# Two transformer layers with softmax and linear attention and routed expert networks

A Trainium2 kernel in Tile, and a series of changes to it. Each change is traced through the code, then its result is given.

Phase a runs low-rank softmax attention over eight batches in a software pipeline with the PE in manual order, then picks two of fourteen experts per token and scatters each normalised token into rows_in, one region of 8,448 rows per expert with 256 zero rows in front. Phase b turns the expert counts into 78 tiles of 256 rows, right-aligned on the last token of each region; fetch, stage, turn, hidden0 and output0 run them through six xr, three wt and two to three PSUM slots per tag and store tile j at row 256·j of rows_out. Phase c gathers the two expert results of each token by `found`, and runs causal linear attention and the second router; phase d runs eight dense experts while a bisection finds each expert's capacity threshold. Reads, writes and slot reuse between engines are ordered by tracked dependences; PE, DVE and SP keep code order inside phase b's expert loop.

## The inputs

The reference program's inputs, by name, type and shape:

~~~text
L0_attn_x: float32 [8, 1024, 128]
L0_attn_Wq: float32 [256, 128]
L0_attn_Wkv_down: float32 [64, 128]
L0_attn_Wk_up: float32 [256, 64]
L0_attn_Wv_up: float32 [256, 64]
L0_attn_Wo: float32 [128, 256]
L0_ffn_gate_w: float32 [14, 128]
L0_ffn_w1: float32 [14, 128, 256]
L0_ffn_b1: float32 [14, 256]
L0_ffn_w2: float32 [14, 256, 128]
L0_ffn_b2: float32 [14, 128]
L1_attn_Wq: float32 [128, 128]
L1_attn_Wk: float32 [128, 128]
L1_attn_Wv: float32 [128, 128]
L1_attn_Wo: float32 [128, 128]
L1_ffn_router_w: float32 [8, 128]
L1_ffn_W1: float32 [8, 128, 512]
L1_ffn_b1: float32 [8, 512]
L1_ffn_W2: float32 [8, 512, 128]
L1_ffn_b2: float32 [8, 128]
~~~

## The kernel

This version passes the check below.

~~~python
from contextlib import ExitStack
import concourse.bass as bass
import concourse.tile as tile
from concourse import mybir
from concourse._compat import with_exitstack
F32 = mybir.dt.float32
BF16 = mybir.dt.bfloat16
U32 = mybir.dt.uint32
AF = mybir.ActivationFunctionType
ALU = mybir.AluOpType
AX = mybir.AxisListType
PSUM = bass.MemoryType.PSUM
P = 128
NB = 8
T = 1024
D = 128
CPB = T // P
NCHUNK = NB * CPB
LN_EPS = 1e-5
HD0 = 32
SCALE0 = HD0 ** -0.5
R0 = 64
E0, F0 = 14, 256
K0 = F0 // P
CAP0 = NB * T
TW0 = 256
TI0 = TW0 // P
NT0 = 2 * NB * T // TW0 + E0
REG0 = TW0 + CAP0
ROWS0 = E0 * REG0 + TW0
B_W1, B_W2, B_B1, B_B2 = 0, F0, F0 + K0 * D, F0 + K0 * D + K0
B_END = B_B2 + D
H1, HD1 = 16, 8
VW = HD1 + 1
FEPS = 1e-6
E1, F1 = 8, 512
K1 = F1 // P
CAP1 = 1280
STEPS1 = 29
NOT_AN_EXPERT = 1000.0
BLK = 512
CPK = BLK // P
NBLK = NB * T // BLK
C_ID, C_CAUS, C_LOW, C_BD, C_HM, C_I14, C_I8, C_SCAN = 0, 128, 256, 384, 528, 532, 546, 554
C_E0 = 618
C_TW = C_E0 + E0 + 1
C_J = C_TW + CAP0 // TW0
C_END = C_J + NT0
@with_exitstack
def tile_two_layers(
    ctx: ExitStack,
    tc: tile.TileContext,
    x, wq, wkd, wku, wvu, wo0, gate, blob0,
    wq1, wkv1, wo1, router, w1b, b1b, w2b, b2b, consts, out,
):
    nc = tc.nc
    keep = ctx.enter_context(tc.tile_pool(name="keep", bufs=1))
    stat = ctx.enter_context(tc.tile_pool(name="stat", bufs=2))
    xs = []
    for b in range(NB):
        xb = keep.tile([P, CPB, D], F32, name=f"x{b}", tag=f"x{b}")
        xs.append(xb)
    nc.sync.dma_start(out=xs[0], in_=x[0].rearrange("(c p) d -> p c d", p=P))
    cst = keep.tile([P, C_END], F32, name="cst")
    nc.scalar.dma_start(out=cst, in_=consts)
    ident = cst[:, C_ID:C_ID + P]
    causal = cst[:, C_CAUS:C_CAUS + P]
    below = cst[:, C_LOW:C_LOW + P]
    blockdiag = cst[:, C_BD:C_BD + H1 * VW]
    headmask = cst[:, C_HM:C_HM + 4]
    scanmask = cst[:, C_SCAN:C_SCAN + NCHUNK]
    ones = keep.tile([P, P], F32, name="ones")
    nc.gpsimd.memset(ones, 1.0)
    mhalf = keep.tile([P, CPB], F32, name="mhalf")
    nc.gpsimd.memset(mhalf, -0.5)
    xT = [None] * NB
    mvs = [keep.tile([P, CPB, 2], F32, name=f"mv{b}", tag=f"mv{b}") for b in range(NB)]
    rstds = [keep.tile([P, CPB], F32, name=f"rs{b}", tag=f"rs{b}") for b in range(NB)]
    def ln_stats(b):
        st = stat.tile([P, CPB, 6], F32, name="bnst")
        for c in range(CPB):
            nc.vector.bn_stats(st[:, c, :], xs[b][:, c, :])
            nc.vector.bn_aggr(mvs[b][:, c, :], st[:, c, :])
        ve = stat.tile([P, CPB], F32, name="ve")
        nc.vector.tensor_scalar(ve, mvs[b][:, :, 1], LN_EPS, None, ALU.add)
        nc.gpsimd.tensor_tensor(rstds[b], ve, mhalf, ALU.pow)
    def ln_apply(dst, b, c):
        nc.vector.tensor_scalar(
            dst, xs[b][:, c, :], mvs[b][:, c, 0:1], rstds[b][:, c:c + 1], ALU.subtract, ALU.mult
        )
    def ln_pieces(b, work, psum, ptag):
        xn = []
        def first():
            ln_stats(b)
            xn.append(work.tile([P, CPB, D], F32, name="xn"))
        def half(h):
            tp = psum.tile([P, CPK, P], F32, name="tp", tag=ptag)
            for i in range(CPK):
                c = h * CPK + i
                ln_apply(xn[0][:, c, :], b, c)
                nc.tensor.transpose(tp[:, i, :], xn[0][:, c, :], ident)
            nc.vector.tensor_copy(xT[b][:, h * BLK:(h + 1) * BLK], tp.rearrange("p c t -> p (c t)"))
        return [first, lambda: half(0), lambda: half(1)]
    def probabilities(b, w_sb, ne, psum, ptag):
        lg = psum.tile([P, CPB, ne], F32, name="lg", tag=ptag)
        for c in range(CPB):
            nc.tensor.matmul(
                lg[:, c, :], lhsT=xT[b][:, c * P:(c + 1) * P], rhs=w_sb, start=True, stop=True
            )
        shape = [P, CPB, ne]
        mx = stat.tile([P, CPB], F32, name="mx")
        nc.vector.tensor_reduce(mx, lg, AX.X, ALU.max)
        pr = stat.tile(shape, F32, name="pr", tag=f"pr{ne}")
        nc.vector.tensor_tensor(pr, lg, mx.unsqueeze(2).to_broadcast(shape), ALU.subtract)
        nc.scalar.activation(pr, pr, AF.Exp)
        sm = stat.tile([P, CPB], F32, name="sm")
        nc.vector.tensor_reduce(sm, pr, AX.X, ALU.add)
        nc.vector.reciprocal(sm, sm)
        nc.vector.tensor_tensor(pr, pr, sm.unsqueeze(2).to_broadcast(shape), ALU.mult)
        return pr
    def first_of_largest(pr, ne, indices, oh, fi=None):
        shape = [P, CPB, ne]
        pm = stat.tile([P, CPB], F32, name="pm")
        nc.vector.tensor_reduce(pm, pr, AX.X, ALU.max)
        cand = stat.tile(shape, F32, name="cand", tag=f"cand{ne}")
        nc.vector.tensor_tensor(cand, pr, pm.unsqueeze(2).to_broadcast(shape), ALU.is_equal)
        nc.vector.scalar_tensor_tensor(
            cand, cand, -NOT_AN_EXPERT, indices.unsqueeze(1).to_broadcast(shape), ALU.mult, ALU.add
        )
        if fi is None:
            fi = stat.tile([P, CPB], F32, name="fi")
        nc.vector.tensor_reduce(fi, cand, AX.X, ALU.min)
        nc.vector.tensor_tensor(oh, cand, fi.unsqueeze(2).to_broadcast(shape), ALU.is_equal)
        return pm
    layer0 = ctx.enter_context(ExitStack())
    routes = layer0.enter_context(tc.tile_pool(name="routes", bufs=1))
    dram = ctx.enter_context(tc.tile_pool(name="dram", bufs=1, space=bass.MemoryType.DRAM))
    rows_in = dram.tile([ROWS0, D], F32, name="rows_in")
    rows_out = dram.tile([NT0 * TW0, D], F32, name="rows_out")
    chosen = routes.tile([P, 2, NB, CPB], F32, name="chosen")
    shares = routes.tile([P, 2, NB, CPB], F32, name="shares")
    ranks = routes.tile([P, 2, NB, CPB], F32, name="ranks")
    counts = routes.tile([P, E0], F32, name="counts")
    nc.gpsimd.memset(counts, 0.0)
    found = routes.tile([P, NB, 2, CPB], U32, name="found")
    layer0w = ctx.enter_context(ExitStack())
    blob = layer0w.enter_context(tc.tile_pool(name="blob", bufs=1)).tile([P, E0, B_END], F32, name="blob")
    with ExitStack() as ph:
        wts = ph.enter_context(tc.tile_pool(name="a_w", bufs=1))
        work = ph.enter_context(tc.tile_pool(name="a_work", bufs=2))
        stat0 = ph.enter_context(tc.tile_pool(name="a_stat", bufs=2))
        sc = ph.enter_context(tc.tile_pool(name="a_sc", bufs=6, space=PSUM))
        pvd = ph.enter_context(tc.tile_pool(name="a_pvd", bufs=1, space=PSUM))
        ph.enter_context(tc.manual_schedule(engines={mybir.EngineType.PE}))
        wkd_sb = wts.tile([P, R0], F32, name="wkd_sb")
        nc.scalar.dma_start(out=wkd_sb, in_=wkd)
        wku_sb = wts.tile([R0, 2 * P], F32, name="wku_sb")
        nc.scalar.dma_start(out=wku_sb, in_=wku)
        wq_sb = wts.tile([P, 2 * P], F32, name="wq_sb")
        nc.scalar.dma_start(out=wq_sb, in_=wq)
        wvu_sb = wts.tile([R0, 8 * HD0], F32, name="wvu_sb")
        nc.scalar.dma_start(out=wvu_sb, in_=wvu)
        wo0_sb = wts.tile([P, 2, D], F32, name="wo0_sb")
        nc.scalar.dma_start(out=wo0_sb, in_=wo0.rearrange("(g p) d -> p g d", p=P))
        gate_sb = wts.tile([P, E0], F32, name="gate_sb")
        nc.scalar.dma_start(out=gate_sb, in_=gate)
        ones_h = wts.tile([P, P], BF16, name="ones_h")
        nc.gpsimd.memset(ones_h, 1.0)
        for b in range(1, NB):
            nc.sync.dma_start(out=xs[b], in_=x[b].rearrange("(c p) d -> p c d", p=P))
        nc.sync.dma_start(out=blob, in_=blob0)
        nil = work.tile([P, TI0 * D], F32, name="nil", tag="nums")
        nc.gpsimd.memset(nil, 0.0)
        nc.gpsimd.dma_start(
            out=rows_in[:E0 * REG0, :].rearrange("(e r) d -> e r d", e=E0)[:, :TW0, :].rearrange(
                "e (p i) d -> p e (i d)", i=TI0
            ),
            in_=nil.unsqueeze(1).to_broadcast([P, E0, TI0 * D]),
        )
        nc.gpsimd.dma_start(
            out=rows_in[E0 * REG0:, :].rearrange("(p i) d -> p (i d)", i=TI0), in_=nil
        )
        kvls, vs, outs = {}, {}, {}
        qTs, kTs, nmps, nbs = {}, {}, {}, {}
        def bank(shape=(P, BLK), name="sc"):
            return sc.tile(list(shape), F32, name=name, tag="sc")
        def ln_pieces0(b, xn):
            def first():
                ln_stats(b)
                xT[b] = work.tile([P, T], F32, name="xT")
                xn.append(work.tile([P, CPB, D], F32, name="xn"))
                for c in range(CPB):
                    nc.gpsimd.tensor_scalar(
                        xn[0][:, c, :], xs[b][:, c, :], mvs[b][:, c, 0:1], rstds[b][:, c:c + 1],
                        ALU.subtract, ALU.mult,
                    )
            def half(h):
                tp = bank((P, CPK, P), "tp")
                for i in range(CPK):
                    nc.tensor.transpose(tp[:, i, :], xn[0][:, h * CPK + i, :], ident)
                nc.scalar.copy(xT[b][:, h * BLK:(h + 1) * BLK], tp.rearrange("p c t -> p (c t)"))
            return [first, lambda: half(0), lambda: half(1)]
        def prep_batch(b):
            kvls[b] = kvl = work.tile([R0, T], F32, name="kvl")
            vs[b] = v = work.tile([P, CPB, 8 * HD0], F32, name="v")
            outs[b] = work.tile([P, 2, T], F32, name="outT")
            def latent(h):
                ps = bank(name="lat")
                cols = slice(h * BLK, (h + 1) * BLK)
                nc.tensor.matmul(ps[:R0, :], lhsT=wkd_sb, rhs=xT[b][:, cols], start=True, stop=True)
                nc.scalar.copy(kvl[:, cols], ps[:R0, :])
            def values(c2):
                ps = bank((P, 2, 8 * HD0), "val")
                for i in range(2):
                    c = 2 * c2 + i
                    nc.tensor.matmul(
                        ps[:, i, :], lhsT=kvl[:, c * P:(c + 1) * P], rhs=wvu_sb, start=True, stop=True
                    )
                nc.scalar.copy(v[:, 2 * c2:2 * c2 + 2, :], ps)
            return (
                ln_pieces0(b, [])
                + [lambda h=h: latent(h) for h in range(2)]
                + [lambda c2=c2: values(c2) for c2 in range(CPB // 2)]
            )
        def prep_group(n):
            b, g = divmod(n, 2)
            qTs[n] = qT = work.tile([P, T], F32, name="qT", bufs=3)
            kTs[n] = kT = work.tile([P, T], F32, name="kT", bufs=3)
            nmps[n] = stat0.tile([P, 4, CPB, 2], F32, name="nmp")
            nbs[n] = work.tile([P, T], BF16, name="nb")
            def project(dst, w, src, h):
                cols = slice(h * BLK, (h + 1) * BLK)
                ps = bank(name="prj")
                nc.tensor.matmul(ps, lhsT=w[:, g * P:(g + 1) * P], rhs=src[b][:, cols], start=True, stop=True)
                nc.scalar.copy(dst[:, cols], ps)
            return [
                lambda dst=dst, w=w, src=src, h=h: project(dst, w, src, h)
                for h in range(2) for dst, w, src in ((qT, wq_sb, xT), (kT, wku_sb, kvls))
            ]
        def largest(n, qc, kb, hp):
            for h in (2 * hp, 2 * hp + 1):
                r = slice(32 * h, 32 * h + 32)
                ps = bank(name="big")
                nc.tensor.matmul(
                    ps, lhsT=qTs[n][r, qc * P:(qc + 1) * P], rhs=kTs[n][r, kb * BLK:(kb + 1) * BLK],
                    start=True, stop=True,
                )
                nc.vector.tensor_reduce(nmps[n][:, h, qc, kb:kb + 1], ps, AX.X, ALU.max, negate=True)
        def spread(n, qb):
            nm = stat0.tile([P, 4, CPK], F32, name="nm")
            nc.vector.tensor_reduce(nm, nmps[n][:, :, qb * CPK:(qb + 1) * CPK, :], AX.X, ALU.min)
            ps = bank(name="nmt")
            nc.tensor.transpose(ps[:4 * CPK, :P], nm.rearrange("p h c -> p (h c)"), ident)
            parts = [stat0.tile([4 * CPK, P], BF16, name=f"part{i}") for i in range(3)]
            rest = stat0.tile([4 * CPK, P], F32, name="rest_m")
            nc.vector.tensor_copy(parts[0], ps[:4 * CPK, :P])
            nc.vector.tensor_tensor(rest, ps[:4 * CPK, :P], parts[0], ALU.subtract)
            nc.vector.tensor_copy(parts[1], rest)
            nc.vector.tensor_tensor(parts[2], rest, parts[1], ALU.subtract)
            for i in range(3):
                for h in range(4):
                    row = 32 * h + i
                    nc.sync.dma_start(
                        out=nbs[n][row:row + 1, qb * BLK:(qb + 1) * BLK].rearrange("o (c t) -> o c t", c=CPK),
                        in_=parts[i][CPK * h:CPK * (h + 1), :],
                    )
        def scores(n, qb, kc, hp, e):
            cols = slice(qb * BLK, (qb + 1) * BLK)
            for h in (2 * hp, 2 * hp + 1):
                r = slice(32 * h, 32 * h + 32)
                r3 = slice(32 * h, 32 * h + 3)
                st = bank(name="st")
                nc.tensor.matmul(st, lhsT=ones_h[r3, :], rhs=nbs[n][r3, cols], start=True, stop=False)
                nc.tensor.matmul(
                    st, lhsT=kTs[n][r, kc * P:(kc + 1) * P], rhs=qTs[n][r, cols], start=False, stop=True
                )
                nc.scalar.activation(e[:, h, :], st, AF.Exp, scale=SCALE0)
        vds, tops = {}, []
        def weigh(n, qb, kc, e, den):
            b, g = divmod(n, 2)
            key = (n, qb, den)
            if kc == 0:
                vds[key] = pvd.tile([P, BLK], F32, name="den" if den else "num")
            for h in range(4):
                c0 = (4 * g + h) * HD0
                nc.tensor.matmul(
                    vds[key][32 * h:32 * h + 32, :],
                    lhsT=ones[:, :HD0] if den else vs[b][:, kc, c0:c0 + HD0], rhs=e[:, h, :],
                    start=kc == 0, stop=kc == CPB - 1,
                )
            if kc == CPB - 1:
                s = work.tile([P, BLK], F32, name="dens" if den else "nums")
                nc.scalar.copy(s, vds.pop(key))
                if den:
                    top = tops.pop()
                    def divide(i):
                        cols = slice(i * 64, (i + 1) * 64)
                        nc.vector.reciprocal(s[:, cols], s[:, cols])
                        nc.gpsimd.tensor_tensor(
                            outs[b][:, g, qb * BLK + i * 64:qb * BLK + (i + 1) * 64], top[:, cols], s[:, cols],
                            ALU.mult,
                        )
                    return [lambda i=i: divide(i) for i in range(BLK // 64)]
                tops.append(s)
            return []
        def finish_batch(b):
            def project(h):
                ps = bank((P, CPK, D), "op")
                for i in range(CPK):
                    c = h * CPK + i
                    for g in range(2):
                        nc.tensor.matmul(
                            ps[:, i, :], lhsT=outs[b][:, g, c * P:(c + 1) * P], rhs=wo0_sb[:, g, :],
                            start=g == 0, stop=g == 1,
                        )
                xv = xs[b][:, h * CPK:(h + 1) * CPK, :]
                nc.vector.tensor_tensor(xv, ps, xv, ALU.add)
            xn, picked = [], []
            def weights():
                pr = probabilities(b, gate_sb, E0, sc, "sc")
                shape = [P, CPB, E0]
                i14 = cst[:, C_I14:C_I14 + E0]
                oh1 = stat0.tile(shape, F32, name="oh1")
                oh2 = stat0.tile(shape, F32, name="oh2", bufs=1)
                picked.extend((oh1, oh2))
                p1 = first_of_largest(pr, E0, i14, oh1, chosen[:, 0, b, :])
                rest = stat0.tile(shape, F32, name="rest", bufs=1)
                nc.vector.scalar_tensor_tensor(rest, oh1, -2.0, pr, ALU.mult, ALU.add)
                p2 = first_of_largest(rest, E0, i14, oh2, chosen[:, 1, b, :])
                s = stat0.tile([P, CPB], F32, name="s12")
                nc.vector.tensor_tensor(s, p1, p2, ALU.add)
                nc.vector.tensor_scalar(s, s, 1e-10, None, ALU.max)
                nc.vector.reciprocal(s, s)
                for k, p in enumerate((p1, p2)):
                    nc.vector.tensor_tensor(shares[:, k, b, :], p, s, ALU.mult)
            def places():
                shape = [P, CPB, E0]
                flat = "p c e -> p (c e)"
                both = stat0.tile(shape, F32, name="rest", bufs=1)
                nc.vector.tensor_tensor(both, picked[0], picked[1], ALU.add)
                ahead = stat0.tile(shape, F32, name="ahead", bufs=1)
                nc.vector.tensor_copy(ahead[:, 0, :], counts)
                for c in range(CPB - 1):
                    nc.vector.tensor_tensor(ahead[:, c + 1, :], ahead[:, c, :], both[:, c, :], ALU.add)
                nc.vector.tensor_tensor(counts, ahead[:, CPB - 1, :], both[:, CPB - 1, :], ALU.add)
                ps = bank(shape, "rk")
                nc.tensor.matmul(
                    ps.rearrange(flat), lhsT=below, rhs=both.rearrange(flat), start=True, stop=False
                )
                nc.tensor.matmul(
                    ps.rearrange(flat), lhsT=ones, rhs=ahead.rearrange(flat), start=False, stop=True
                )
                at = stat0.tile([P, 2, CPB], U32, name="at")
                for k in range(2):
                    pick = stat0.tile(shape, F32, name="cand", tag=f"cand{E0}")
                    nc.vector.tensor_tensor(pick, ps, picked[k], ALU.mult)
                    nc.vector.tensor_reduce(ranks[:, k, b, :], pick, AX.X, ALU.add)
                    to = stat0.tile([P, CPB], F32, name="to")
                    nc.vector.scalar_tensor_tensor(
                        to, chosen[:, k, b, :], float(REG0), ranks[:, k, b, :], ALU.mult, ALU.add
                    )
                    nc.vector.tensor_scalar(at[:, k, :], to, float(TW0), None, ALU.add)
                for c in range(CPB):
                    for k in range(2):
                        ins = nc.gpsimd.indirect_dma_start(
                            out=rows_in, out_offset=bass.IndirectOffsetOnAxis(ap=at[:, k, c:c + 1], axis=0),
                            in_=xn[0][:, c, :], in_offset=None,
                        )
                        tc.declare_no_dep(ins.ins, group="rows_in", reason="rows are distinct")
                        tc.add_to_no_dep_group("rows_in", ins.ins)
            return [lambda: project(0), lambda: project(1)] + ln_pieces0(b, xn) + [weights, places]
        NG = 2 * NB
        HALF = [(qb, kc, hp) for qb in range(2) for kc in range(CPB) for hp in range(2)]
        def smax_step(n, u):
            qc, kb, hp = u // 4, (u // 2) % 2, u % 2
            largest(n, qc, kb, 1 - hp)
        for piece in prep_batch(0) + prep_group(0):
            piece()
        more = prep_group(1)
        for u in range(len(HALF)):
            smax_step(0, u)
            if u % 16 == 15:
                spread(0, u // 16)
            if u % 8 == 7:
                more[u // 8]()
        weighing, dividing = None, []
        for n in range(NG):
            b, g = divmod(n, 2)
            pieces = []
            if g == 0 and b + 1 < NB:
                pieces += prep_batch(b + 1)
                late_group = n + 2
            if g == 1 and b:
                pieces += finish_batch(b - 1)
            pieces = [(p,) for p in pieces]
            if n + 2 < NG:
                pieces.append(None)
            done, queue = 0, []
            for p in pieces:
                queue += prep_group(n + 2) if p is None else list(p)
            for u, (qb, kc, hp) in enumerate(HALF):
                if hp == 0:
                    e = work.tile([P, 4, BLK], F32, name="e", bufs=3)
                scores(n, qb, kc, hp, e)
                if n + 1 < NG:
                    smax_step(n + 1, u)
                    if u % 16 == 15:
                        spread(n + 1, u // 16)
                if weighing is not None:
                    dividing += weigh(*weighing, den=hp == 1)
                if dividing:
                    dividing.pop(0)()
                if hp == 1:
                    weighing = (n, qb, kc, e)
                upto = (u + 1) * len(queue) // len(HALF)
                for piece in queue[done:upto]:
                    piece()
                done = upto
        weigh(*weighing, den=False)
        for piece in weigh(*weighing, den=True):
            piece()
        for piece in finish_batch(NB - 1):
            piece()
    with ExitStack() as ph:
        tab = ph.enter_context(tc.tile_pool(name="b_tab", bufs=1))
        work = ph.enter_context(tc.tile_pool(name="b_work", bufs=2))
        px = ph.enter_context(tc.tile_pool(name="b_px", bufs=2, space=PSUM))
        ph_ps = ph.enter_context(tc.tile_pool(name="b_ph", bufs=3, space=PSUM))
        py_ps = ph.enter_context(tc.tile_pool(name="b_py", bufs=2, space=PSUM))
        pc = ph.enter_context(tc.tile_pool(name="b_pc", bufs=1, space=PSUM))
        tot = pc.tile([P, E0], F32, name="tot")
        nc.tensor.matmul(tot, lhsT=ones, rhs=counts, start=True, stop=True)
        per = CAP0 // TW0
        grid = tab.tile([P, E0, per], F32, name="grid")
        nc.vector.tensor_tensor(
            grid, tot.unsqueeze(2).to_broadcast([P, E0, per]),
            cst[:, C_TW:C_TW + per].unsqueeze(1).to_broadcast([P, E0, per]), ALU.is_gt,
        )
        tiles = tab.tile([P, E0], F32, name="tiles")
        nc.vector.tensor_reduce(tiles, grid, AX.X, ALU.add)
        base = tab.tile([P, E0], F32, name="base")
        upto = tab.tile([P, E0], F32, name="upto")
        nc.vector.tensor_tensor_scan(upto, ones[:, :E0], tiles, 0.0, ALU.mult, ALU.add)
        jshape = [1, NT0, E0]
        past = tab.tile(jshape, F32, name="past")
        nc.vector.tensor_tensor(
            past, upto[0:1].unsqueeze(1).to_broadcast(jshape),
            cst[0:1, C_J:C_J + NT0].unsqueeze(2).to_broadcast(jshape), ALU.is_le,
        )
        ej = tab.tile([1, NT0], F32, name="ej")
        nc.vector.tensor_reduce(ej, past, AX.X, ALU.add)
        nc.vector.tensor_scalar(ej, ej, float(E0 - 1), None, ALU.min)
        exp_j = tab.tile([1, NT0], mybir.dt.int32, name="exp_j")
        nc.vector.tensor_copy(exp_j, ej)
        lead = tab.tile([P, E0 + 1], F32, name="lead")
        nc.vector.scalar_tensor_tensor(base, upto, float(-TW0), tot, ALU.mult, ALU.add)
        nc.vector.tensor_copy(lead[:, E0:], cst[:, C_E0 + E0:C_E0 + E0 + 1])
        nc.vector.tensor_tensor(lead[:, :E0], base, cst[:, C_E0:C_E0 + E0], ALU.add)
        hop = tab.tile([P, E0], F32, name="hop")
        nc.vector.tensor_tensor(hop, lead[:, 1:], lead[:, :E0], ALU.subtract)
        nc.vector.tensor_tensor(past, past, hop[0:1].unsqueeze(1).to_broadcast(jshape), ALU.mult)
        rj = tab.tile([1, NT0], F32, name="rj")
        nc.vector.tensor_reduce(rj, past, AX.X, ALU.add)
        nc.vector.scalar_tensor_tensor(rj, cst[0:1, C_J:C_J + NT0], float(TW0), rj, ALU.mult, ALU.add)
        nc.vector.tensor_scalar(rj, rj, lead[0:1, 0:1], float(E0 * REG0), ALU.add, ALU.min)
        row_j = tab.tile([1, NT0], mybir.dt.int32, name="row_j")
        nc.vector.tensor_copy(row_j, rj)
        def fetch(j):
            r = nc.sync.value_load(row_j[0:1, j:j + 1], min_val=0, max_val=ROWS0 - TW0)
            t = work.tile([P, TI0, D], F32, name="xr", bufs=6)
            nc.sync.dma_start(
                out=t, in_=rows_in[bass.ds(r, TW0), :].rearrange("(p i) d -> p i d", i=TI0)
            )
            return t
        def stage(j):
            e = nc.vector.value_load(exp_j[0:1, j:j + 1], min_val=0, max_val=E0 - 1)
            t = work.tile([P, 1, B_END], F32, name="wt", bufs=3)
            nc.vector.tensor_copy(t, blob[:, bass.ds(e, 1), :])
            return t[:, 0, :]
        def turn(t):
            ps = px.tile([P, TI0, P], F32, name="px")
            for i in range(TI0):
                nc.tensor.transpose(ps[:, i, :], t[:, i, :], ident)
            xt = work.tile([P, TW0], F32, name="xt", bufs=3)
            nc.vector.tensor_copy(xt, ps.rearrange("p i t -> p (i t)"))
            return xt
        def hidden0(w, xt):
            g = work.tile([P, K0, TW0], F32, name="g", bufs=3)
            ps = ph_ps.tile([P, K0, TW0], F32, name="ph")
            for k in range(K0):
                nc.tensor.matmul(
                    ps[:, k, :], lhsT=w[:, B_W1 + k * P:B_W1 + (k + 1) * P], rhs=xt, start=True, stop=True
                )
                nc.scalar.activation(g[:, k, :], ps[:, k, :], AF.Gelu, bias=w[:, B_B1 + k:B_B1 + k + 1])
            return g
        def output0(j, w, g):
            ps = py_ps.tile([P, TI0, D], F32, name="py")
            for i in range(TI0):
                for k in range(K0):
                    nc.tensor.matmul(
                        ps[:, i, :], lhsT=g[:, k, i * P:(i + 1) * P],
                        rhs=w[:, B_W2 + k * D:B_W2 + (k + 1) * D], start=k == 0, stop=k == K0 - 1,
                    )
            y = work.tile([P, TI0, D], F32, name="y", bufs=4)
            nc.vector.tensor_tensor(
                y, ps, w[:, B_B2:B_B2 + D].unsqueeze(1).to_broadcast([P, TI0, D]), ALU.add
            )
            nc.gpsimd.dma_start(
                out=rows_out[j * TW0:(j + 1) * TW0, :].rearrange("(p i) d -> p i d", i=TI0), in_=y
            )
        with tc.manual_schedule(
            engines={mybir.EngineType.PE, mybir.EngineType.DVE, mybir.EngineType.SP}
        ):
            made, ahead = [], [fetch(j) for j in range(4)]
            ready = [(stage(0), turn(ahead.pop(0)))]
            for j in range(NT0):
                if j + 4 < NT0:
                    ahead.append(fetch(j + 4))
                if ahead:
                    ready.append((stage(j + 1), turn(ahead.pop(0))))
                w, xt = ready.pop(0)
                made.append((j, w, hidden0(w, xt)))
                if len(made) > 1:
                    output0(*made.pop(0))
            output0(*made.pop(0))
        shape = [P, CPB, E0]
        for b in range(NB):
            for k in range(2):
                pick = work.tile(shape, F32, name="pick")
                nc.vector.tensor_tensor(
                    pick, chosen[:, k, b, :].unsqueeze(2).to_broadcast(shape),
                    cst[:, C_J:C_J + E0].unsqueeze(1).to_broadcast(shape), ALU.is_equal,
                )
                nc.vector.tensor_tensor(pick, pick, base.unsqueeze(1).to_broadcast(shape), ALU.mult)
                to = work.tile([P, CPB], F32, name="to")
                nc.vector.tensor_reduce(to, pick, AX.X, ALU.add)
                nc.vector.tensor_tensor(found[:, b, k, :], ranks[:, k, b, :], to, ALU.subtract)
    layer0w.close()
    def combine(b, work):
        got = work.tile([P, 2, CPB, D], F32, name="got")
        for c in range(CPB):
            for k in range(2):
                nc.gpsimd.indirect_dma_start(
                    out=got[:, k, c, :], out_offset=None, in_=rows_out,
                    in_offset=bass.IndirectOffsetOnAxis(ap=found[:, b, k, c:c + 1], axis=0),
                )
        acc = work.tile([P, CPB, D], F32, name="acc", bufs=1)
        for c in range(CPB):
            ln_apply(acc[:, c, :], b, c)
            for k in range(2):
                nc.vector.scalar_tensor_tensor(
                    acc[:, c, :], got[:, k, c, :], shares[:, k, b, c:c + 1], acc[:, c, :], ALU.mult, ALU.add
                )
        nc.vector.tensor_scalar(acc, acc, -100.0, 100.0, ALU.max, ALU.min)
        nc.gpsimd.tensor_tensor(xs[b], xs[b], acc, ALU.add)
    tokens = ctx.enter_context(tc.tile_pool(name="tokens", bufs=1))
    xT = [tokens.tile([P, T], F32, name=f"xT{b}", tag=f"xT{b}") for b in range(NB)]
    ohs = [keep.tile([P, CPB, E1], F32, name=f"oh{b}", tag=f"oh{b}") for b in range(NB)]
    pv = keep.tile([P, E1, NCHUNK], F32, name="pv")
    late = ctx.enter_context(tc.tile_pool(name="late", bufs=1))
    w1_sb, w2_sb = [], []
    for e in range(E1):
        t = late.tile([P, F1], F32, name=f"W1_{e}", tag=f"W1_{e}")
        nc.sync.dma_start(out=t, in_=w1b[e])
        w1_sb.append(t)
        t = late.tile([P, K1, D], F32, name=f"W2_{e}", tag=f"W2_{e}")
        nc.sync.dma_start(out=t, in_=w2b[e].rearrange("(k p) d -> p k d", p=P))
        w2_sb.append(t)
    b1_sb = late.tile([P, E1, K1], F32, name="B1_sb")
    nc.scalar.dma_start(out=b1_sb, in_=b1b)
    b2_sb = late.tile([E1, D], F32, name="B2_sb")
    nc.scalar.dma_start(out=b2_sb, in_=b2b)
    b2_0 = late.tile([P, D], F32, name="B2_0")
    nc.scalar.dma_start(out=b2_0, in_=b2b[0:1, :].to_broadcast([P, D]))
    with ExitStack() as ph:
        wts = ph.enter_context(tc.tile_pool(name="c_w", bufs=1))
        work = ph.enter_context(tc.tile_pool(name="c_work", bufs=2))
        pa = ph.enter_context(tc.tile_pool(name="c_pa", bufs=4, space=PSUM))
        po = ph.enter_context(tc.tile_pool(name="c_po", bufs=2, space=PSUM))
        pm = ph.enter_context(tc.tile_pool(name="c_pm", bufs=2, space=PSUM))
        wq_sb = wts.tile([P, D], F32, name="wq1_sb")
        nc.scalar.dma_start(out=wq_sb, in_=wq1)
        wkv_sb = wts.tile([P, 2 * D], F32, name="wkv1_sb")
        nc.scalar.dma_start(out=wkv_sb, in_=wkv1)
        wo_sb = wts.tile([P, D], F32, name="wo1_sb")
        nc.scalar.dma_start(out=wo_sb, in_=wo1)
        router_sb = wts.tile([P, E1], F32, name="router_sb")
        nc.scalar.dma_start(out=router_sb, in_=router)
        def linear_attention(b):
            for piece in ln_pieces(b, work, pm, "pm"):
                piece()
            qT = work.tile([P, T], F32, name="qT1")
            kT = work.tile([P, T], F32, name="kT1")
            for h in range(2):
                cols = slice(h * BLK, (h + 1) * BLK)
                for dst, w in ((qT, wq_sb), (kT, wkv_sb[:, :D])):
                    ps = pm.tile([P, BLK], F32, name="ps", tag="pm")
                    nc.tensor.matmul(ps, lhsT=w, rhs=xT[b][:, cols], start=True, stop=True)
                    nc.vector.tensor_scalar(dst[:, cols], ps, 0.0, FEPS, ALU.max, ALU.add)
            qm = work.tile([P, 4, T], F32, name="qm", bufs=1)
            for j in range(4):
                nc.vector.tensor_scalar(qm[:, j, :], qT, headmask[:, j:j + 1], None, ALU.mult)
            state = work.tile([P, H1 * VW], F32, name="state", bufs=3)
            nc.gpsimd.memset(state, 0.0)
            for h in range(2):
                att = work.tile([P, CPK, D], F32, name="att")
                for i in range(CPK):
                    c = h * CPK + i
                    cols = slice(c * P, (c + 1) * P)
                    ps = pm.tile([P, 2 * D], F32, name="ps", tag="pm")
                    nc.tensor.matmul(ps, lhsT=xT[b][:, cols], rhs=wkv_sb, start=True, stop=True)
                    kk = work.tile([P, D], F32, name="kk")
                    nc.vector.tensor_scalar(kk, ps[:, :D], 0.0, FEPS, ALU.max, ALU.add)
                    va = work.tile([P, H1, VW], F32, name="va")
                    nc.gpsimd.memset(va[:, :, HD1:VW], 1.0)
                    nc.scalar.copy(
                        va[:, :, :HD1], ps[:, D:].rearrange("p (h m) -> p h m", h=H1)
                    )
                    am = work.tile([P, H1, P], F32, name="am")
                    for g in range(4):
                        r = slice(32 * g, 32 * g + 32)
                        a = pa.tile([P, 4, P], F32, name="a")
                        nc.tensor.matmul(a, lhsT=kT[r, cols], rhs=qm[r, :, cols], start=True, stop=True)
                        nc.vector.tensor_tensor(
                            am[:, 4 * g:4 * g + 4, :], a,
                            causal.unsqueeze(1).to_broadcast([P, 4, P]), ALU.mult,
                        )
                    o = po.tile([P, H1, VW], F32, name="o")
                    nc.tensor.matmul(
                        o.rearrange("p h m -> p (h m)"), lhsT=qT[:, cols], rhs=state,
                        start=True, stop=False,
                    )
                    for hh in range(H1):
                        nc.tensor.matmul(
                            o[:, hh, :], lhsT=am[:, hh, :], rhs=va[:, hh, :],
                            start=False, stop=hh == H1 - 1,
                        )
                    if c < CPB - 1:
                        ps = pm.tile([P, H1 * VW], F32, name="ps", tag="pm")
                        nc.tensor.matmul(
                            ps, lhsT=kk, rhs=va.rearrange("p h m -> p (h m)"), start=True, stop=True
                        )
                        add = work.tile([P, H1 * VW], F32, name="add")
                        nc.vector.tensor_tensor(add, ps, blockdiag, ALU.mult)
                        after = work.tile([P, H1 * VW], F32, name="state", bufs=3)
                        nc.gpsimd.tensor_tensor(after, state, add, ALU.add)
                        state = after
                    z = work.tile([P, H1], F32, name="z")
                    nc.vector.tensor_scalar(z, o[:, :, HD1], FEPS, None, ALU.add)
                    nc.vector.reciprocal(z, z)
                    nc.vector.tensor_tensor(
                        att[:, i, :].rearrange("p (h m) -> p h m", h=H1), o[:, :, :HD1],
                        z.unsqueeze(2).to_broadcast([P, H1, HD1]), ALU.mult,
                    )
                tp = pm.tile([P, CPK, P], F32, name="ps", tag="pm")
                for i in range(CPK):
                    nc.tensor.transpose(tp[:, i, :], att[:, i, :], ident)
                attT = work.tile([P, CPK, P], F32, name="attT", bufs=1)
                nc.scalar.copy(attT, tp)
                py = pm.tile([P, CPK, D], F32, name="ps", tag="pm")
                for i in range(CPK):
                    nc.tensor.matmul(py[:, i, :], lhsT=attT[:, i, :], rhs=wo_sb, start=True, stop=True)
                xv = xs[b][:, h * CPK:(h + 1) * CPK, :]
                nc.vector.tensor_tensor(xv, py, xv, ALU.add)
        def route(b):
            for piece in ln_pieces(b, work, pm, "pm"):
                piece()
            pr = probabilities(b, router_sb, E1, pm, "pm")
            top = first_of_largest(pr, E1, cst[:, C_I8:C_I8 + E1], ohs[b])
            nc.vector.tensor_tensor(
                pv[:, :, b * CPB:(b + 1) * CPB].rearrange("p e c -> p c e"), ohs[b],
                top.unsqueeze(2).to_broadcast([P, CPB, E1]), ALU.mult,
            )
        combine(0, work)
        for b in range(NB):
            if b + 1 < NB:
                combine(b + 1, work)
            linear_attention(b)
            if b:
                route(b - 1)
        route(NB - 1)
    with ExitStack() as ph:
        res = ph.enter_context(tc.tile_pool(name="d_res", bufs=1))
        work = ph.enter_context(tc.tile_pool(name="d_work", bufs=2))
        ph_ps = ph.enter_context(tc.tile_pool(name="d_ph", bufs=4, space=PSUM))
        py_ps = ph.enter_context(tc.tile_pool(name="d_py", bufs=2, space=PSUM))
        pc_ps = ph.enter_context(tc.tile_pool(name="d_pc", bufs=2, space=PSUM))
        ys = [res.tile([P, CPK, D], F32, name=f"y{i}", tag=f"y{i}") for i in range(NBLK)]
        y0s = [res.tile([P, CPK, D], F32, name=f"y0{i}", tag=f"y0{i}") for i in range(NBLK)]
        def hidden1(blk, e):
            b, h = divmod(blk, 2)
            g = work.tile([P, K1, BLK], F32, name="h")
            for k in range(K1):
                ps = ph_ps.tile([P, BLK], F32, name="ph")
                nc.tensor.matmul(
                    ps, lhsT=w1_sb[e][:, k * P:(k + 1) * P],
                    rhs=xT[b][:, h * BLK:(h + 1) * BLK], start=True, stop=True,
                )
                if k % 2:
                    nc.vector.tensor_scalar(g[:, k, :], ps, b1_sb[:, e, k:k + 1], 0.0, ALU.add, ALU.max)
                else:
                    nc.scalar.activation(g[:, k, :], ps, AF.Relu, bias=b1_sb[:, e, k:k + 1])
            return g
        def output1(blk, e, g):
            b, h = divmod(blk, 2)
            y = ys[blk]
            if e == 0:
                tp = py_ps.tile([P, CPK, P], F32, name="py")
                for i in range(CPK):
                    nc.tensor.transpose(tp[:E1, i, :], ohs[b][:, h * CPK + i, :], ident)
                ohT = work.tile([E1, CPK, P], F32, name="ohT", bufs=1)
                nc.vector.tensor_copy(ohT, tp[:E1])
                pb = py_ps.tile([P, CPK, D], F32, name="py")
                for i in range(CPK):
                    nc.tensor.matmul(pb[:, i, :], lhsT=ohT[:, i, :], rhs=b2_sb, start=True, stop=True)
                nc.scalar.copy(y, pb)
            py = py_ps.tile([P, CPK, D], F32, name="py")
            for i in range(CPK):
                for k in range(K1):
                    nc.tensor.matmul(
                        py[:, i, :], lhsT=g[:, k, i * P:(i + 1) * P], rhs=w2_sb[e][:, k, :],
                        start=k == 0, stop=k == K1 - 1,
                    )
            if e == 0:
                nc.vector.tensor_tensor(
                    y0s[blk], py, b2_0.unsqueeze(1).to_broadcast([P, CPK, D]), ALU.add
                )
            for i in range(CPK):
                nc.vector.scalar_tensor_tensor(
                    y[:, i, :], py[:, i, :], ohs[b][:, h * CPK + i, e:e + 1], y[:, i, :],
                    ALU.mult, ALU.add,
                )
        full = [P, E1, NCHUNK]
        thr = res.tile([P, E1], F32, name="thr")
        nc.vector.memset(thr, 0.0)
        cmp = res.tile(full, F32, name="cmp")
        def wide(t):
            return t.unsqueeze(2).to_broadcast(full)
        def count(t):
            n = work.tile([P, E1], F32, name="n")
            nc.vector.tensor_reduce(n, t, AX.X, ALU.add)
            ps = pc_ps.tile([P, E1], F32, name="pc", tag="pc")
            nc.tensor.matmul(ps, lhsT=ones, rhs=n, start=True, stop=True)
            return ps
        def narrow(i):
            bit = 0.5 ** i
            cand = work.tile([P, E1], F32, name="candidate")
            nc.vector.tensor_scalar(cand, thr, bit, None, ALU.add)
            nc.vector.tensor_tensor(cmp, pv, wide(cand), ALU.is_ge)
            n = count(cmp)
            up = work.tile([P, E1], F32, name="up")
            nc.vector.tensor_scalar(up, n, float(CAP1), bit, ALU.is_ge, ALU.mult)
            nc.vector.tensor_tensor(thr, thr, up, ALU.add)
        kept = res.tile([P, NCHUNK], F32, name="kept")
        drop = res.tile([P, NCHUNK], F32, name="drop")
        def decide():
            above = res.tile(full, F32, name="above")
            nc.vector.tensor_tensor(above, pv, wide(thr), ALU.is_gt)
            room = work.tile([P, E1], F32, name="room")
            nc.vector.tensor_scalar(room, count(above), -1.0, float(CAP1), ALU.mult, ALU.add)
            at = res.tile(full, F32, name="at")
            nc.vector.tensor_tensor(at, pv, wide(thr), ALU.is_equal)
            flat = "p e c -> p (e c)"
            before = pc_ps.tile(full, F32, name="pc", tag="pc")
            nc.tensor.matmul(before.rearrange(flat), lhsT=below, rhs=at.rearrange(flat), start=True, stop=True)
            total = pc_ps.tile(full, F32, name="pc", tag="pc")
            nc.tensor.matmul(total.rearrange(flat), lhsT=ones, rhs=at.rearrange(flat), start=True, stop=True)
            nc.vector.tensor_copy(cmp, scanmask.unsqueeze(1).to_broadcast(full))
            rank = res.tile(full, F32, name="rank")
            nc.vector.tensor_tensor_scan(
                rank.rearrange(flat), cmp.rearrange(flat), total.rearrange(flat), 0.0, ALU.mult, ALU.add
            )
            nc.vector.tensor_tensor(rank, rank, total, ALU.subtract)
            nc.vector.tensor_tensor(rank, before, rank, ALU.add)
            nc.vector.tensor_tensor(rank, rank, wide(room), ALU.is_lt)
            nc.vector.tensor_tensor(at, at, rank, ALU.mult)
            nc.vector.tensor_tensor(above, above, at, ALU.add)
            nc.vector.tensor_scalar(cmp, pv, 0.0, None, ALU.is_gt)
            nc.vector.tensor_tensor(above, above, cmp, ALU.mult)
            nc.vector.tensor_reduce(kept, above.rearrange("p e c -> p c e"), AX.X, ALU.add)
            nc.vector.tensor_scalar(drop, kept, -1.0, 1.0, ALU.mult, ALU.add)
        last = None
        n = 0
        for blk in range(NBLK):
            for e in range(E1):
                g = hidden1(blk, e)
                if last is not None:
                    output1(*last)
                last = (blk, e, g)
                if n % 3 == 2:
                    if n // 3 < STEPS1:
                        narrow(n // 3)
                    elif n // 3 == STEPS1:
                        decide()
                n += 1
        output1(*last)
        for blk in range(NBLK):
            b, h = divmod(blk, 2)
            for i in range(CPK):
                c = h * CPK + i
                xv = xs[b][:, c, :]
                cc = b * CPB + c
                nc.vector.scalar_tensor_tensor(
                    xv, ys[blk][:, i, :], kept[:, cc:cc + 1], xv, ALU.mult, ALU.add
                )
                nc.vector.scalar_tensor_tensor(
                    xv, y0s[blk][:, i, :], drop[:, cc:cc + 1], xv, ALU.mult, ALU.add
                )
            nc.sync.dma_start(
                out=out[b, h * BLK:(h + 1) * BLK, :].rearrange("(c p) d -> p c d", p=P),
                in_=xs[b][:, h * CPK:(h + 1) * CPK, :],
            )
def _constants(np):
    c = np.zeros((P, C_END), np.float32)
    p = np.arange(P)
    c[:, C_ID:C_ID + P] = np.eye(P)
    c[:, C_CAUS:C_CAUS + P] = p[None, :] >= p[:, None]
    c[:, C_LOW:C_LOW + P] = p[:, None] < p[None, :]
    c[:, C_BD:C_BD + H1 * VW] = np.repeat(p[:, None] // HD1 == np.arange(H1)[None, :], VW, axis=1)
    c[:, C_HM:C_HM + 4] = (p[:, None] // HD1) % 4 == np.arange(4)[None, :]
    c[:, C_I14:C_I14 + E0] = np.arange(E0) + NOT_AN_EXPERT
    c[:, C_I8:C_I8 + E1] = np.arange(E1) + NOT_AN_EXPERT
    c[:, C_SCAN:C_SCAN + NCHUNK] = np.arange(NCHUNK) > 0
    c[:, C_E0:C_E0 + E0] = np.arange(E0) * REG0 + TW0
    c[:, C_E0 + E0] = E0 * REG0
    c[:, C_TW:C_TW + CAP0 // TW0] = np.arange(CAP0 // TW0) * TW0
    c[:, C_J:C_J + NT0] = np.arange(NT0)
    return c
def kernel(**inputs):
    import numpy as np
    import concourse.bacc as bacc
    from concourse.bass_utils import run_bass_kernel_spmd
    a = {k: np.asarray(v) for k, v in inputs.items()}
    given = {
        "x": a["L0_attn_x"],
        "wq": a["L0_attn_Wq"].T,
        "wkd": a["L0_attn_Wkv_down"].T,
        "wku": a["L0_attn_Wk_up"].T,
        "wvu": a["L0_attn_Wv_up"].T,
        "wo0": a["L0_attn_Wo"].T,
        "gate": a["L0_ffn_gate_w"].T,
        "blob0": np.concatenate(
            [
                a["L0_ffn_w1"].transpose(1, 0, 2),
                a["L0_ffn_w2"].reshape(E0, K0, P, D).transpose(2, 0, 1, 3).reshape(P, E0, K0 * D),
                a["L0_ffn_b1"].reshape(E0, K0, P).transpose(2, 0, 1),
                np.broadcast_to(a["L0_ffn_b2"], (P, E0, D)),
            ],
            axis=2,
        ),
        "wq1": a["L1_attn_Wq"].T,
        "wkv1": np.concatenate([a["L1_attn_Wk"].T, a["L1_attn_Wv"].T], axis=1),
        "wo1": a["L1_attn_Wo"].T,
        "router": a["L1_ffn_router_w"].T,
        "w1b": a["L1_ffn_W1"],
        "b1b": a["L1_ffn_b1"].reshape(E1, K1, P).transpose(2, 0, 1),
        "w2b": a["L1_ffn_W2"],
        "b2b": a["L1_ffn_b2"],
        "consts": _constants(np),
    }
    nc = bacc.Bacc("TRN2", target_bir_lowering=False, num_devices=1)
    arrays, args = {}, []
    for name, v in given.items():
        v = np.ascontiguousarray(v)
        arrays[f"in_{name}"] = v
        args.append(nc.dram_tensor(f"in_{name}", v.shape, mybir.dt.from_np(v.dtype), kind="ExternalInput").ap())
    args.append(nc.dram_tensor("out_x", (NB, T, D), F32, kind="ExternalOutput").ap())
    with tile.TileContext(nc) as tc:
        tile_two_layers(tc, *args)
    r = run_bass_kernel_spmd(nc, [arrays], core_ids=[0])
    return r.results[0]["out_x"]
~~~

## The check

Each version is built for the chip and then run in the instruction-level simulator with its race detector on. The run must end, and the outputs must be finite and agree with the reference within bounds. A version can fail by a data race (a PSUM bank conflict among them), a semaphore race, a deadlock, NaN or inf, wrong values, a read of memory that it has not written, or a refusal by the build. The simulator fills memory that was never written with NaN and refuses most reads of bytes that still belong to an earlier tile. Tile gives a tile its slot at its first write; tiles of one tag take their slots in the order in which the code first writes them, while other ready work may be reordered; a deadlock over slots is found when the kernel is built.

## Change 1, to the kernel above

~~~diff
--- before.py
+++ after.py
@@ -486,12 +486,12 @@
             return xt
         def hidden0(w, xt):
             g = work.tile([P, K0, TW0], F32, name="g", bufs=3)
-            ps = ph_ps.tile([P, K0, TW0], F32, name="ph")
             for k in range(K0):
+                ps = ph_ps.tile([P, TW0], F32, name="ph")
                 nc.tensor.matmul(
-                    ps[:, k, :], lhsT=w[:, B_W1 + k * P:B_W1 + (k + 1) * P], rhs=xt, start=True, stop=True
-                )
-                nc.scalar.activation(g[:, k, :], ps[:, k, :], AF.Gelu, bias=w[:, B_B1 + k:B_B1 + k + 1])
+                    ps, lhsT=w[:, B_W1 + k * P:B_W1 + (k + 1) * P], rhs=xt, start=True, stop=True
+                )
+                nc.scalar.activation(g[:, k, :], ps, AF.Gelu, bias=w[:, B_B1 + k:B_B1 + k + 1])
             return g
         def output0(j, w, g):
             ps = py_ps.tile([P, TI0, D], F32, name="py")
~~~

The change gives each of the K0 matmuls in hidden0 its own PSUM tile `ps` of tag "ph", where one tile held both halves before. Two things are to be checked: whether each "ph" slot taken again under bufs=3 has been read by its Gelu activation before the next matmul writes it, and whether both halves of `g` are written before output0 reads them.

Each call hidden0(j) now makes two "ph" tiles of 1 KiB, one bank each; with px 2, ph 3, py 2 and pc 1 all eight banks are in use. Tile m = 2j + k takes the slot of tile m − 3. For k = 0 that is the second half of j − 2, for k = 1 the first half of j − 1. A slot is released only after all accessors of its tile, here one matmul and one Gelu, so the new matmul waits for that Gelu. The Gelu needs its own matmul, earlier in PE order, and a g slot: g(j − 1) replaces g(j − 4), read by output0(j − 4) in iteration j − 3. Every wait points backwards in the code.

K0 is 2, and the activations write `g[:, k, :]` for k = 0 and k = 1, all of g. output0(j) comes one iteration later through `if len(made) > 1:`, or after the loop for the last j, and its four matmuls read `g[:, k, i * P:(i + 1) * P]`. Each depends on the Gelu that wrote its half, so both halves are present when read.

Verdict: it passes the check.

Result: the version passed the check.

## Change 2, to the kernel above

This one passes the check and is taken as given; a later change starts from it.

~~~diff
--- before.py
+++ after.py
@@ -422,13 +422,12 @@
         for piece in finish_batch(NB - 1):
             piece()
     with ExitStack() as ph:
-        tab = ph.enter_context(tc.tile_pool(name="b_tab", bufs=1))
-        work = ph.enter_context(tc.tile_pool(name="b_work", bufs=2))
-        px = ph.enter_context(tc.tile_pool(name="b_px", bufs=2, space=PSUM))
-        ph_ps = ph.enter_context(tc.tile_pool(name="b_ph", bufs=3, space=PSUM))
-        py_ps = ph.enter_context(tc.tile_pool(name="b_py", bufs=2, space=PSUM))
-        pc = ph.enter_context(tc.tile_pool(name="b_pc", bufs=1, space=PSUM))
-        tot = pc.tile([P, E0], F32, name="tot")
+        tab = ph.enter_context(tc.tile_pool(name="b_tab", bufs=1, reuse_waits="tile"))
+        work = ph.enter_context(tc.tile_pool(name="b_work", bufs=2, reuse_waits="tile"))
+        px = ph.enter_context(tc.tile_pool(name="b_px", bufs=2, space=PSUM, reuse_waits="tile"))
+        ph_ps = ph.enter_context(tc.tile_pool(name="b_ph", bufs=4, space=PSUM, reuse_waits="tile"))
+        py_ps = ph.enter_context(tc.tile_pool(name="b_py", bufs=2, space=PSUM, reuse_waits="tile"))
+        tot = px.tile([P, E0], F32, name="tot", tag="px")
         nc.tensor.matmul(tot, lhsT=ones, rhs=counts, start=True, stop=True)
         per = CAP0 // TW0
         grid = tab.tile([P, E0, per], F32, name="grid")
~~~

## Change 3, to the kernel above

~~~diff
--- before.py
+++ after.py
@@ -523,6 +523,9 @@
                 if len(made) > 1:
                     output0(*made.pop(0))
             output0(*made.pop(0))
+        base = tab.tile([P, E0], F32, name="base")
+        nc.vector.tensor_tensor(base, upto, tiles, ALU.subtract)
+        nc.vector.tensor_scalar(base, base, float(TW0), None, ALU.mult)
         shape = [P, CPB, E0]
         for b in range(NB):
             for k in range(2):
~~~

The change allocates a second tile `base` in tab after the expert loop and fills it with TW0 times the difference of `upto` and `tiles`. Two things are to be checked: whether `found`, computed as `ranks` minus the selected `base`, names the row of rows_out that output0 wrote for that token, and whether the earlier `base` has no reader left when its slot is rewritten.

A token of rank r for expert e lies in row e·REG0 + 256 + r of rows_in. fetch(j) starts at 256·j + `lead`[e], where `lead`[e] is tot − 256·upto + e·REG0 + 256, and output0 stores tile j at row 256·j. The token's result is thus in row r − tot + 256·upto, which is `ranks` minus the first `base`.

The new `base` is 256·(upto − tiles), while `nc.vector.tensor_tensor(found[:, b, k, :], ranks[:, k, b, :], to, ALU.subtract)` still subtracts. `found` becomes r − 256·(upto − tiles). Before its conversion to U32 it falls short of the right row by (256·tiles − tot) + 512·(upto − tiles), which is at least 512 rows for every expert with at least one tile before it.

The slot itself is in order: the first `base` is read for `lead` before the loop, its release orders the rewrite, and `upto` and `tiles` keep their own slots. The indices are what is wrong: combine gathers rows that belong to other tokens, other experts or padding, and adds them to `xs` under this token's shares.

Verdict: it gives wrong values.

Result: the version gave wrong values.

~~~text
output 0 (8, 1024, 128): relative error 2.569e-01 (under 2e-2 is asked for); farthest at (1, 812, 84): -2.1544594764709473 for 0.9093140363693237
~~~

## Change 4, on top of change 2

~~~diff
--- before.py
+++ after.py
@@ -464,15 +464,30 @@
         nc.vector.tensor_scalar(rj, rj, lead[0:1, 0:1], float(E0 * REG0), ALU.add, ALU.min)
         row_j = tab.tile([1, NT0], mybir.dt.int32, name="row_j")
         nc.vector.tensor_copy(row_j, rj)
+        LOADED = 6
+        def looked_up(table, engine, top):
+            held = {}
+            def value(j):
+                if j not in held:
+                    n = min(LOADED, NT0 - j)
+                    _, values = nc.values_load_multi_w_load_instructions(
+                        table[0:1, j:j + n], engines=[engine], min_val=0, max_val=top,
+                        skip_runtime_bounds_check_because="the table is clamped where it is made",
+                    )
+                    held.update(zip(range(j, j + n), values))
+                return held.pop(j)
+            return value
+        row_of = looked_up(row_j, mybir.EngineType.SP, E0 * REG0)
+        expert_of = looked_up(exp_j, mybir.EngineType.DVE, E0 - 1)
         def fetch(j):
-            r = nc.sync.value_load(row_j[0:1, j:j + 1], min_val=0, max_val=ROWS0 - TW0)
+            r = row_of(j)
             t = work.tile([P, TI0, D], F32, name="xr", bufs=6)
             nc.sync.dma_start(
                 out=t, in_=rows_in[bass.ds(r, TW0), :].rearrange("(p i) d -> p i d", i=TI0)
             )
             return t
         def stage(j):
-            e = nc.vector.value_load(exp_j[0:1, j:j + 1], min_val=0, max_val=E0 - 1)
+            e = expert_of(j)
             t = work.tile([P, 1, B_END], F32, name="wt", bufs=3)
             nc.vector.tensor_copy(t, blob[:, bass.ds(e, 1), :])
             return t[:, 0, :]
@@ -485,12 +500,12 @@
             return xt
         def hidden0(w, xt):
             g = work.tile([P, K0, TW0], F32, name="g", bufs=3)
-            ps = ph_ps.tile([P, K0, TW0], F32, name="ph")
             for k in range(K0):
+                ps = ph_ps.tile([P, TW0], F32, name="ph")
                 nc.tensor.matmul(
-                    ps[:, k, :], lhsT=w[:, B_W1 + k * P:B_W1 + (k + 1) * P], rhs=xt, start=True, stop=True
-                )
-                nc.scalar.activation(g[:, k, :], ps[:, k, :], AF.Gelu, bias=w[:, B_B1 + k:B_B1 + k + 1])
+                    ps, lhsT=w[:, B_W1 + k * P:B_W1 + (k + 1) * P], rhs=xt, start=True, stop=True
+                )
+                nc.scalar.activation(g[:, k, :], ps, AF.Gelu, bias=w[:, B_B1 + k:B_B1 + k + 1])
             return g
         def output0(j, w, g):
             ps = py_ps.tile([P, TI0, D], F32, name="py")
~~~

The change loads entries of row_j and exp_j up to LOADED at a time, and gives each matmul in hidden0 its own "ph" tile. Two things are to be checked: whether each value popped by fetch or stage is entry j and its register is intact when used, and whether each reused "ph" slot has been read by its Gelu before the next matmul writes it.

`value` loads entries j to j + 5 when j is absent, pairs them by `held.update(zip(range(j, j + n), values))` and pops j. fetch and stage are each called for 0 to 77 in order, so 78 entries make 13 loads, and each load finds `held` empty. The six values before it have gone to their DMAs or copies, which stand earlier on the same engine; SP and DVE are in the manual order, so no load rewrites a register ahead of its user. The bound E0·REG0 equals ROWS0 − TW0, both 118,272, and rj is clamped to it. The lowest row of an expert's first tile is above e·REG0, since its count exceeds 256·(tiles − 1).

In hidden0, "ph" tile 2j + k takes, with four slots, that of tile 2(j − 2) + k. The Gelu of that tile wrote half k of g(j − 2), which output0(j − 2) read on the PE in iteration j − 1. The PE reaches hidden0(j) in iteration j, after those matmuls, so both Gelus have finished.

Verdict: it passes the check.

Result: the version passed the check.

## Change 5, to the kernel above

~~~diff
--- before.py
+++ after.py
@@ -143,6 +143,17 @@
     counts = routes.tile([P, E0], F32, name="counts")
     nc.gpsimd.memset(counts, 0.0)
     found = routes.tile([P, NB, 2, CPB], U32, name="found")
+    nil = routes.tile([P, TI0 * D], F32, name="nil")
+    nc.gpsimd.memset(nil, 0.0)
+    nc.gpsimd.dma_start(
+        out=rows_in[:E0 * REG0, :].rearrange("(e r) d -> e r d", e=E0)[:, :TW0, :].rearrange(
+            "e (p i) d -> p e (i d)", i=TI0
+        ),
+        in_=nil.unsqueeze(1).to_broadcast([P, E0, TI0 * D]),
+    )
+    nc.gpsimd.dma_start(
+        out=rows_in[E0 * REG0:, :].rearrange("(p i) d -> p (i d)", i=TI0), in_=nil
+    )
     layer0w = ctx.enter_context(ExitStack())
     blob = layer0w.enter_context(tc.tile_pool(name="blob", bufs=1)).tile([P, E0, B_END], F32, name="blob")
     with ExitStack() as ph:
~~~

The change adds a zero tile `nil` to routes and a pair of DMAs that zero the padding rows of rows_in, ahead of the existing pair in phase a. Two things are to be checked: whether routes with `nil` fits in SBUF beside every pool open with it, and whether both zeroing pairs are ordered against each other and before any access that needs those rows.

Per partition, with tiles padded to 32 bytes, the pools open before a_stat hold: keep 41,152 bytes (eight `xs` of 4,096 each, cst, and the later ohs and pv among them), stat 3,520, routes 2,112, blob 35,968, a_w 4,672 and a_work 118,784. Together that is 206,208. The Trainium skill's SBUF page leaves about 208 KiB of a partition usable, 212,992 bytes, so at most 6,784 remain. a_stat, the last SBUF pool of phase a, needs 6,592.

`nil = routes.tile([P, TI0 * D], F32, name="nil")` is 256 floats, 1,024 bytes, in a pool that stays open. The sum becomes 207,232 and at most 5,760 bytes remain for the 6,592 of a_stat. The nil of phase a shares tag "nums" with a larger tile, so it gives nothing back.

The two zeroing pairs write the same zeros to the same rows from gpsimd, and their order is a tracked write after write. No instruction gets that far: a_stat cannot be placed, and the build stops there.

Verdict: the build refuses it.

Result: the version was refused by the build.

~~~text
ValueError: Not enough space for pool "a_stat" with 6.4375 kb per partition, max_allocated=0 in MemoryType.SB. There was 5.46875 kb per partition left
  Pool allocated at kernel.py:162
  line 880, in kernel: tile_two_layers(tc, *args)
~~~

## Change 6, to the kernel above

~~~diff
--- before.py
+++ after.py
@@ -523,6 +523,9 @@
                 if len(made) > 1:
                     output0(*made.pop(0))
             output0(*made.pop(0))
+        base = tab.tile([P, E0], F32, name="base")
+        nc.vector.tensor_tensor(base, upto, tiles, ALU.subtract)
+        nc.vector.tensor_scalar(base, base, float(TW0), None, ALU.mult)
         shape = [P, CPB, E0]
         for b in range(NB):
             for k in range(2):
@@ -534,7 +537,7 @@
                 nc.vector.tensor_tensor(pick, pick, base.unsqueeze(1).to_broadcast(shape), ALU.mult)
                 to = work.tile([P, CPB], F32, name="to")
                 nc.vector.tensor_reduce(to, pick, AX.X, ALU.add)
-                nc.vector.tensor_tensor(found[:, b, k, :], ranks[:, k, b, :], to, ALU.subtract)
+                nc.vector.tensor_tensor(found[:, b, k, :], to, ranks[:, k, b, :], ALU.add)
     layer0w.close()
     def combine(b, work):
         got = work.tile([P, 2, CPB, D], F32, name="got")
~~~

The change recomputes `base` after the expert loop as TW0 times `upto` minus `tiles`, and forms `found` by adding `ranks` to the selected `base`. Two things are to be checked: whether the second `base` takes its slot in tab only after the first one's last read, and whether `found` names the row of rows_out where output0 stored the row that fetch read for that token.

The second `base` has the name of the first in tab, whose bufs is 1, so it takes the same slot. The first is read by `nc.vector.tensor_tensor(lead[:, :E0], base, cst[:, C_E0:C_E0 + E0], ALU.add)` before the expert loop; the `pick` product further down now reads the second. The release of the first depends on that add, so the rewrite follows it. `upto` and `tiles` have slots of their own and still hold their values.

For `found`, take expert e with count tot. Its last tile, j = upto − 1, starts at 256·j + `lead`[e] = e·REG0 + tot and ends exactly behind the last token. Tiles are right-aligned, and the first one begins with 256·tiles − tot zero rows. Rank r therefore stands at row 256·(upto − tiles) + (256·tiles − tot) + r of rows_out. The new `found` is 256·(upto − tiles) + r and omits the middle term. With a count of 1,100, five tiles, it is 180 rows short: ranks below 180 fetch results of zero rows, and the others those of the token 180 ranks earlier.

Verdict: it gives wrong values.

Result: the version gave wrong values.

~~~text
output 0 (8, 1024, 128): relative error 2.935e-01 (under 2e-2 is asked for); farthest at (4, 283, 102): -2.4737935066223145 for 1.1800485849380493
~~~

## Change 7, to the kernel above

~~~diff
--- before.py
+++ after.py
@@ -226,7 +226,7 @@
             b, g = divmod(n, 2)
             qTs[n] = qT = work.tile([P, T], F32, name="qT", bufs=3)
             kTs[n] = kT = work.tile([P, T], F32, name="kT", bufs=3)
-            nmps[n] = stat0.tile([P, 4, CPB, 2], F32, name="nmp")
+            nmps[n] = stat.tile([P, 4, CPB, 2], F32, name="nmp")
             nbs[n] = work.tile([P, T], BF16, name="nb")
             def project(dst, w, src, h):
                 cols = slice(h * BLK, (h + 1) * BLK)
@@ -247,7 +247,7 @@
                 )
                 nc.vector.tensor_reduce(nmps[n][:, h, qc, kb:kb + 1], ps, AX.X, ALU.max, negate=True)
         def spread(n, qb):
-            nm = stat0.tile([P, 4, CPK], F32, name="nm")
+            nm = stat.tile([P, 4, CPK], F32, name="nm")
             nc.vector.tensor_reduce(nm, nmps[n][:, :, qb * CPK:(qb + 1) * CPK, :], AX.X, ALU.min)
             ps = bank(name="nmt")
             nc.tensor.transpose(ps[:4 * CPK, :P], nm.rearrange("p h c -> p (h c)"), ident)
~~~

The change allocates `nmp` and `nm` from stat, open for the whole kernel, in place of stat0, open for phase a only. Two things are to be checked: whether stat with these tiles fits in SBUF beside the pools of every phase, and whether each `nmp` slot is written for a later group only after spread has made its last read of the earlier one.

`nmp` is 256 bytes per partition and `nm` 64; at two buffers each they add 640 bytes to stat, 3,520 to 4,160, and take 640 from a_stat. Phase a, where both pools are open, keeps its total. In phase b the open pools come to 119,360 bytes. In phase c keep, stat, routes, tokens, late, c_w and c_work come to 205,344, and in phase d, with d_res at 74,272 and d_work at 18,688, to 207,072. The Trainium skill's SBUF page gives about 208 KiB usable, 212,992 bytes, so every phase fits.

With two slots, `nmp` of group n + 2 replaces that of group n. Group n is reduced and read during iteration n − 1, or in the prologue for group 0: `spread` reads it at u = 15 and u = 31. The first `largest` for group n + 2 stands in iteration n + 1, a whole iteration behind, and waits for the release that those reads feed. No other tile of stat has the tag "nmp" or "nm", so nothing else rotates these slots.

Verdict: it passes the check.

Result: the version passed the check.
